# A change to a kernel

A Trainium2 kernel in raw Bass. Each change is traced through the code before it is run; then its result is given, and at the end why.

## The inputs

The reference program's inputs, by name, type and shape:

~~~text
x: float32 [6250, 256]
src: int32 [200000]
dst: int32 [200000]
edge_weight: float32 [200000]
L0_gnn_weight: float32 [256, 256]
L0_gnn_bias: float32 [256]
L0_mix_Wq: float32 [256, 256]
L0_mix_bq: float32 [256]
L0_mix_Wk: float32 [256, 256]
L0_mix_bk: float32 [256]
L0_mix_Wv: float32 [256, 256]
L0_mix_bv: float32 [256]
L0_mix_Wo: float32 [256, 256]
L0_mix_bo: float32 [256]
L0_mix_W1: float32 [256, 1024]
L0_mix_b1: float32 [1024]
L0_mix_W2: float32 [1024, 256]
L0_mix_b2: float32 [256]
L0_mix_ln1_g: float32 [256]
L0_mix_ln1_b: float32 [256]
L0_mix_ln2_g: float32 [256]
L0_mix_ln2_b: float32 [256]
L0_ffn_gamma: float32 [256]
L0_ffn_beta: float32 [256]
L0_ffn_Wr: float32 [256, 8]
L0_ffn_br: float32 [8]
L0_ffn_W1: float32 [8, 256, 512]
L0_ffn_b1: float32 [8, 512]
L0_ffn_W2: float32 [8, 512, 256]
L0_ffn_b2: float32 [8, 256]
~~~

## The kernel

This version passes the check below. Parts that the changes do not touch are left out, as marked.

~~~python
import concourse.bass as bass
from concourse import mybir
from contextlib import ExitStack
F32 = mybir.dt.float32
F32R = mybir.dt.float32r
I32 = mybir.dt.int32
U32 = mybir.dt.uint32
ALU = mybir.AluOpType
ACT = mybir.ActivationFunctionType
ds = bass.ds
P = 128
N = 6250
NE = 200000
D = 256
KC = D // P
NH = 8
DH = D // NH
FF = 1024
FC = FF // P
E = 8
H = 512
HC = H // P
EPS = 1e-5
NB = -(-N // P)
LASTN = N - (NB - 1) * P
GB = 4
FULL = NB // GB
assert NB == FULL * GB + 1
EC = -(-NE // P)
TAILE = NE - (P - 1) * EC
SH = 8
SCAT_STEPS = -(-EC // (2 * SH))
ECP = SCAT_STEPS * 2 * SH
GT = 4
GS = GT * P
NG = (P * EC + GS * NB) // GS
HALF_G = 2
GATHER_STEPS = -(-NG // (2 * HALF_G))
NG = GATHER_STEPS * 2 * HALF_G
NT = NG * GT
HT = HALF_G * GT
CARRY = 2 * HALF_G
ZERO_DMAS = 16
STATB = 7
assert NB % STATB == 0
def wait(eng, sem, value, passed=None):
    eng.wait_ge(sem, value)
def wait_apart(eng, sem, value, passed):
    eng.wait_ge(sem, value)
    eng.sem_inc(passed, 1)
class Chain:
    def __init__(self, eng, sem, passed=None):
        self.eng, self.sem, self.base, self.off, self.k, self.passed = eng, sem, 0, 0, 0, passed
    def __call__(self, ins, apart=False):
        self.k += 1
        ins.then_inc(self.sem, 1)
        (wait_apart if apart else wait)(self.eng, self.sem, self.off + (self.base + self.k), self.passed)
    def turn(self, i, per):
        self.base, self.off, self.k = self.base + self.k, i * per, 0
    def end_turn(self, per):
        assert self.k == per, (self.k, per)
    def after(self, turns, per):
        self.base, self.off, self.k = self.base + turns * per, 0, 0
def over_groups(eng, chain, per, body):
    if chain is not None:
        chain.turn(0, 0)
    with eng.Fori(0, FULL) as g:
        if chain is not None:
            chain.off, chain.k = g * per, 0
        body(g, GB)
        if chain is not None:
            chain.end_turn(per)
    if chain is not None:
        chain.after(FULL, per)
    body(FULL, 1)
LO_CREDIT, GELU_CREDIT, DOWN_CREDIT, READ_CREDIT = 2, 1, 2 * GB, GB
PREPARE_SEQ = 4 + 2 + 3 + 4 + 4
def over_pairs(eng, chain, per, body):
    assert FULL % 2 == 0
    if chain is not None:
        chain.turn(0, 0)
    with eng.Fori(0, FULL // 2 - 1) as i:
        if chain is not None:
            chain.off, chain.k = i * per, 0
        over_pairs.turn = i
        for k in range(2):
            body(i * 2 + k, k, GB, GB)
        if chain is not None:
            chain.end_turn(per)
    if chain is not None:
        chain.after(FULL // 2 - 1, per)
    body(FULL - 2, 0, GB, GB)
    body(FULL - 1, 1, GB, 1)
    body(FULL, 0, 1, 0)
def program(nc, x, src, dst, edge_weight, gnn_w, gnn_b, Wq, bq, Wk, bk, Wv, bv, Wo, bo,
            W1, b1, W2, b2, ln1_g, ln1_b, ln2_g, ln2_b, gamma, beta, Wr, br, eW1, eb1, eW2, eb2, out):
    support = nc.dram_tensor("support", (NB * P, D), F32).ap()
    slots = nc.dram_tensor("slots", (P * NT + (ECP - EC) * P, 4), F32).ap()
    xnb = nc.dram_tensor("xnb", (NB * P, D), F32).ap()
    resid = nc.dram_tensor("resid", (NB * P, D), F32).ap()
    agg = nc.dram_tensor("agg", ((NB + NG) * P, D), F32).ap()
    ctx = ExitStack()
    with ctx:
        def sem(name):
            return ctx.enter_context(nc.semaphore(name))
        def alloc(stack, name, shape, dt=F32):
            return stack.enter_context(nc.sbuf_tensor(name, shape, dt))
        ident = alloc(ctx, "ident", [P, P])
        iota_row = alloc(ctx, "iota_row", [P, P])
        ones = alloc(ctx, "ones", [P, P])
        eps_col = alloc(ctx, "eps_col", [P, 1])
        ps = [ctx.enter_context(nc.psum_tensor(f"ps{i}", [P, 512], F32)) for i in range(8)]
        early = ExitStack()
        R = alloc(early, "R", [P, NB, D])
        mv = alloc(early, "mv", [P, NB, 2])
        rstd = alloc(early, "rstd", [P, NB])
        rec = alloc(early, "rec", [P, ECP, 4])
        pos_i = alloc(early, "pos_i", [P, ECP], I32)
        cnt = alloc(early, "cnt", [P, NB])
        base = alloc(early, "base", [P, NB])
# ... lines 121 to 125 left out
        iota_g = alloc(early, "iota_g", [P, NG])
        keep = alloc(early, "keep", [P, NG])
        dest_f = alloc(early, "dest_f", [P, NG])
        dest_i = alloc(early, "dest_i", [P, NG], I32)
# ... lines 130 to 132 left out
        st_rec = [alloc(early, f"st_rec{h}", [P, SH, 4]) for h in range(2)]
        st_pos = [alloc(early, f"st_pos{h}", [P, SH], I32) for h in range(2)]
        st_tab = [alloc(early, f"st_tab{h}", [P, HT, 4]) for h in range(2)]
        big = alloc(early, "big", [P, 2, HT, D])
        rows = [big[:, h, :, :] for h in range(2)]
        uT = big[:, :, :, :].rearrange("p h t d -> p (h t d)").rearrange("p (f t) -> p f t", f=FC)
        mid = alloc(early, "mid", [P, 2, HT * P])
        hot = [mid[:, h, :].rearrange("p (t n) -> p t n", t=HT) for h in range(2)]
        xn = mid[:, 0, :].rearrange("p (t d) -> p t d", t=GB)
        xnT = mid[:, 1, :].rearrange("p (c t) -> p c t", c=KC)
        carry = alloc(early, "carry", [P, CARRY, D])
        wg_sb = alloc(early, "wg_sb", [P, KC, D])
        wkv_sb = alloc(early, "wkv_sb", [P, KC, 2 * D])
# ... lines 146 to 159 left out
        ksum = alloc(early, "ksum", [P, KC])
        ksel = alloc(early, "ksel", [P, KC, P])
        stats = alloc(early, "stats", [P, STATB, 6])
        smv = alloc(early, "smv", [P, STATB, 2])
        gmv = alloc(early, "gmv", [P, GB, 2])
        grs = alloc(early, "grs", [P, GB])
        edge = ExitStack()
        hi = alloc(edge, "hi", [P, EC])
        ea = alloc(edge, "ea", [P, EC])
        eb = alloc(edge, "eb", [P, EC])
        ec = alloc(edge, "ec", [P, EC])
        gflags = ea[:, 0:3 * NG].rearrange("p (k g) -> p k g", k=3)
        edge.close()
        qneg = alloc(early, "qneg", [P, KC, GB * P])
        qphi = alloc(early, "qphi", [P, KC, GB * P])
        attnT = alloc(early, "attnT", [P, KC, GB * P])
        h1 = alloc(early, "h1", [P, GB, D])
        tmp = alloc(early, "tmp", [P, GB, D])
# ... lines 178 to 211 left out
        consts = sem("consts")
# ... lines 213 to 225 left out
        flags_summed = sem("flags_summed")
        pos_done = sem("pos_done")
        dest_done = sem("dest_done")
# ... lines 229 to 266 left out
        mix_done = sem("mix_done")
        tab_in = [sem(f"tab_in{h}") for h in range(2)]
        gathered = [sem(f"gathered{h}") for h in range(2)]
        hot_done = [sem(f"hot_done{h}") for h in range(2)]
        summed = [sem(f"summed{h}") for h in range(2)]
        carried = sem("carried")
        agg_stored = [sem(f"agg_stored{c}") for c in range(CARRY)]
        xnb_ready = sem("xnb_ready")
        xnb_stored = sem("xnb_stored")
        resid_stored = sem("resid_stored")
        late_in = sem("late_in")
        stage_in = [sem(f"stage_in{k}") for k in range(2)]
        whi_done = sem("whi_done")
# ... lines 280 to 302 left out
        MIXW_DMAS = 18
        LATE_DMAS = 6
        block = ctx.enter_context(nc.Block())
        @block.sync
        def _(sp):
# ... lines 308 to 319 left out
                sp.dma_start(row_b[:, n, :], a.partition_broadcast(P)).then_inc(mixw_in, 16)
            sp.dma_start(bkv_b[:, 0:D], bk.partition_broadcast(P)).then_inc(mixw_in, 16)
            sp.dma_start(bkv_b[:, D:2 * D], bv.partition_broadcast(P)).then_inc(mixw_in, 16)
            with nc.allow_non_contiguous_dma(reason="bias columns, a few kilobytes"):
                sp.dma_start(bq_col[:, :], bq.rearrange("(c p) -> p c", p=P)).then_inc(mixw_in, 16)
                sp.dma_start(b1_col[:, :], b1.rearrange("(c p) -> p c", p=P)).then_inc(mixw_in, 16)
            sp.wait_ge(pos_done, 1)
            def stage(it, h):
                col = it * (2 * SH) + h * SH
                sp.dma_start(st_rec[h][:, :, :], rec[:, ds(col, SH), :]).then_inc(staged[h], 16)
                sp.dma_start(st_pos[h][:, :], pos_i[:, ds(col, SH)]).then_inc(staged[h], 16)
            for h in range(2):
                stage(0, h)
            with sp.Fori(1, SCAT_STEPS) as it:
                for h in range(2):
                    sp.wait_ge(scattered[h], it * (16 * SH))
                    stage(it, h)
            for h in range(2):
                sp.wait_ge(scattered[h], SCAT_STEPS * 16 * SH)
            table = slots[0:P * NT, :].rearrange("(p t) c -> p t c", p=P)
            def load_slots(it, h):
                sp.dma_start(st_tab[h][:, :, :], table[:, ds(it * (2 * HT) + h * HT, HT), :]).then_inc(tab_in[h], 16)
            for h in range(2):
                load_slots(0, h)
            with sp.Fori(1, GATHER_STEPS) as it:
                for h in range(2):
                    sp.wait_ge(gathered[h], it * (16 * HT))
                    sp.wait_ge(hot_done[h], it)
                    load_slots(it, h)
            sp.wait_ge(carried, NG)
            for h in range(2):
                sp.wait_ge(gathered[h], GATHER_STEPS * 16 * HT)
            for c in range(CARRY):
                sp.wait_ge(agg_stored[c], NG // CARRY * 16)
            sp.wait_ge(resid_stored, 16 * (FULL + 1))
            sp.wait_ge(xnb_stored, 16 * (FULL + 1))
            for n, a in enumerate((gamma, beta)):
                sp.dma_start(lrow_b[:, n, :], a.partition_broadcast(P)).then_inc(late_in, 16)
            sp.dma_start(br_b[:, :], br.partition_broadcast(P)).then_inc(late_in, 16)
            sp.dma_start(eb2_sb[:, :], eb2).then_inc(late_in, 16)
# ... lines 360 to 364 left out
                    sp.wait_ge(wlo_done, 2 * (e - 1) + 1)
                sp.dma_start(work[:, 2 * (e % 2), :].rearrange("p (c n) -> p c n", c=KC),
                             eW1[e, :, :].rearrange("(c p) n -> p c n", p=P)).then_inc(stage_in[e % 2], 16)
                sp.dma_start(work[:, 2 * (e % 2) + 1, :].rearrange("p (c n) -> p c n", c=HC),
                             eW2[e, :, :].rearrange("(c p) n -> p c n", p=P)).then_inc(stage_in[e % 2], 16)
            sp.wait_ge(wlo_done, 2 * E + 1)
            def store_group(g, k, nb):
                sp.wait_ge(down_read, g * (E * GB) + (E * nb + READ_CREDIT))
                if nb == GB:
                    sp.dma_start(out[ds(g * (GB * P), GB * P), :].rearrange("(t p) d -> p t d", p=P),
                                 y[k]).then_inc(out_stored[k], 16)
                else:
                    sp.dma_start(out[g * (GB * P):N, :], y[k][0:LASTN, 0, :]).then_inc(out_stored[k], 16)
            def load_group(n, k, nb, before):
                row = n * (GB * P)
                if before:
                    sp.wait_ge(zt_done, n * KC)
                for to, a in ((ag, agg), (xb, xnb)):
                    sp.dma_start(to[:, 0:nb, :], a[ds(row, nb * P), :].rearrange("(t p) d -> p t d", p=P)).then_inc(group_in[k], 16)
                if before == 2:
                    sp.wait_ge(out_stored[k], (n // 2 if isinstance(n, int) else before_pairs[0]) * 16)
                sp.dma_start(y[k][:, 0:nb, :], resid[ds(row, nb * P), :].rearrange("(t p) d -> p t d", p=P)).then_inc(group_in[k], 16)
            before_pairs = [0]
            load_group(0, 0, GB, 0)
# ... lines 389 to 398 left out
            store_group(FULL, 0, 1)
            sp.wait_ge(out_stored[0], 16 * (FULL // 2 + 1))
            sp.wait_ge(out_stored[1], 16 * (FULL // 2))
        @block.gpsimd
        def _(pool):
# ... lines 404 to 410 left out
                                   pattern=[[1, P]], channel_multiplier=-1))
            bv3 = blockones[:, :].rearrange("p (h d) -> p h d", d=DH)
            seq(pool.affine_select(out=bv3, in_=ones[:, :].rearrange("p (h d) -> p h d", d=DH), compare_op=ALU.is_ge,
                                   fill=0.0, base=0, pattern=[[-DH, P // DH], [0, DH]], channel_multiplier=1))
            pool.affine_select(out=bv3, in_=bv3, compare_op=ALU.is_ge, fill=0.0, base=DH - 1,
                               pattern=[[DH, P // DH], [0, DH]], channel_multiplier=-1).then_inc(consts, 1)
            if ECP > EC:
                pool.iota(pos_i[:, EC:ECP], [[P, ECP - EC]], base=P * NT, channel_multiplier=1).then_inc(consts, 1)
            pool.wait_ge(slots_zero, 16 * ZERO_DMAS)
            with pool.Fori(0, SCAT_STEPS) as it:
                for h in range(2):
                    wait_apart(pool, staged[h], it * 32 + 32, pool_passed)
                    for j in range(SH):
                        pool.indirect_dma_start(
                            out=slots, out_offset=bass.IndirectOffsetOnAxis(ap=st_pos[h][:, j:j + 1], axis=0),
                            in_=st_rec[h][:, j, :], in_offset=None).then_inc(scattered[h], 16)
            pool.wait_ge(sup_stored, 16 * (FULL + 1))
            def gather(it, h):
                wait_apart(pool, tab_in[h], it * 16 + 16, pool_passed)
                for j in range(HT):
                    pool.indirect_dma_start(
                        out=rows[h][:, j, :], out_offset=None, in_=support,
                        in_offset=bass.IndirectOffsetOnAxis(ap=st_tab[h][:, j, 0:1].bitcast(I32), axis=0)
                    ).then_inc(gathered[h], 16)
            pool.wait_ge(mix_done, FULL + 1)
            for h in range(2):
                gather(0, h)
            with pool.Fori(1, GATHER_STEPS) as it:
                for h in range(2):
                    pool.wait_ge(summed[h], it * HALF_G)
                    gather(it, h)
        @block.tensor
        def _(pe):
            pe.wait_ge(consts, 1)
            pe.wait_ge(counts_done, 1)
            pe.matmul(ps[6][:, 0:NB], lhsT=tri[:, :], rhs=cnt[:, :], start=True, stop=True)
            pe.matmul(ps[6][:, 64:64 + NB], lhsT=ones[:, :], rhs=cnt[:, :], start=True, stop=True)
            pe.matmul(ps[6][0:NB, 128:129], lhsT=cnt[:, :], rhs=ones[:, 0:1], start=True, stop=True).then_inc(sums_ready, 1)
            pe.wait_ge(gb_done, 1)
            pe.matmul(ps[5][0:NB, 0:1], lhsT=tri[0:NB, 0:NB], rhs=gcol[0:NB, 0:1], start=True, stop=True).then_inc(sg_ready, 1)
            pe.wait_ge(flags_done, 1)
            for k, bank in enumerate((6, 7, 5)):
                last = pe.matmul(ps[bank][:, 0:NG], lhsT=ones[0:NB, :], rhs=gflags[0:NB, k, :], start=True, stop=True)
            last.then_inc(flags_summed, 1)
            pe.wait_ge(dest_done, 1)
            def transposes(nb, source, banks, done):
                for c in range(KC):
                    for j in range(nb):
                        last = pe.transpose(ps[banks[c]][:, j * P:(j + 1) * P], source[:, j, c * P:(c + 1) * P], ident[:, :])
                last.then_inc(done, 1)
# ... lines 461 to 467 left out
                def products(j):
                    if j >= 2:
                        pe.wait_ge(kv_read, g * GB + (j - 1))
                        pe.wait_ge(sup_read, g * GB + (j - 1))
                    for c in range(KC):
                        last = pe.matmul(ps[2 + j % 2][:, :], lhsT=xnT[:, c, j * P:(j + 1) * P], rhs=wkv_sb[:, c, :],
                                         start=(c == 0), stop=(c == KC - 1))
                    last.then_inc(kv_done, 1)
                    for c in range(KC):
                        last = pe.matmul(ps[4 + j % 2 * 2][:, 0:D], lhsT=xnT[:, c, j * P:(j + 1) * P],
                                         rhs=wg_sb[:, c, :], start=(c == 0), stop=(c == KC - 1))
                    last.then_inc(sup_done, 1)
                def accumulate(j):
                    pe.wait_ge(kphi_done, g * GB + (j + 1))
                    for c in range(KC):
                        last = pe.matmul(ps[5][:, c * (P + 4):c * (P + 4) + P + 1], lhsT=kphi[0:rowsn, j % 2, c * P:(c + 1) * P],
                                         rhs=vaug[0:rowsn, j % 2, c, 0:P + 1], start=False, stop=False, skip_group_check=True)
                    last.then_inc(acc_done, 1)
# ... lines 486 to 490 left out
            over_groups(pe, None, 0, pass1)
            pe.matmul(ps[5][:, 0:2 * (P + 4)], lhsT=zeros[:, 0:P], rhs=zeros[:, 0:2 * (P + 4)], start=False, stop=True).then_inc(kvacc_done, 1)
            pe.wait_ge(kvbd_done, 1)
            def pass2(g, nb):
                T = nb * P
# ... lines 496 to 531 left out
            def sum_half(it, h, wait_free):
                pe.wait_ge(hot_done[h], it + 1)
                pe.wait_ge(gathered[h], it * (16 * HT) + 16 * HT)
                for q in range(HALF_G):
                    c = h * HALF_G + q
                    if wait_free:
                        pe.wait_ge(carried, it * CARRY + (c + 1 - CARRY))
                    for t in range(GT):
                        k = q * GT + t
                        last = pe.matmul(ps[c][:, 0:D], lhsT=hot[h][:, k, :], rhs=rows[h][:, k, :],
                                         start=(t == 0), stop=(t == GT - 1))
                    last.then_inc(summed[h], 1)
# ... lines 544 to 549 left out
            def split_product(to, a, b, first=True, last=True):
                for n, (s, m) in enumerate(((0, 0), (0, 1), (1, 0))):
                    ins = pe.matmul(to, lhsT=a(s), rhs=b(m), start=(first and n == 0), stop=(last and n == 2))
                return ins
# ... lines 554 to 586 left out
            def up(g, e, k, nb):
                T = nb * P
                for f in range(HC):
                    c = e * HC + f
                    if f == 0:
                        pe.wait_ge(gelu_done, g * (E * HC) + (c + GELU_CREDIT))
                    if f == 3:
                        pe.wait_ge(gelu_done, g * (E * HC) + (c - 2 + GELU_CREDIT))
                    for kc in range(KC):
                        last = split_product(ps[f % 3][:, 0:T], lambda s: up_w[s][:, e, kc, f * P:(f + 1) * P],
                                             lambda m: z_s[m][:, k, kc, 0:T], kc == 0, kc == KC - 1)
                    last.then_inc(up_done, 1)
            def down(g, e, nb):
                pe.wait_ge(lo_done, g * (E * HC) + (e * HC + HC + LO_CREDIT))
                for j in range(nb):
                    read = (e - 1) * nb + j + 1 if e else j + 1 - GB
                    pe.wait_ge(down_read, g * (E * GB) + (read + READ_CREDIT))
                    for f in range(HC):
                        last = split_product(ps[4 + j][:, 0:D], lambda s: hid_s[s][:, e % 2, f, j * P:(j + 1) * P],
                                             lambda m: down_w[m][:, e, f, :], f == 0, f == HC - 1)
                    last.then_inc(down_done, 1)
            def group(g, k, nb, nb_next):
                for e in range(E):
                    if e + 1 < E:
                        up(g, e + 1, k, nb)
                    elif nb_next:
                        up(g + 1, 0, 1 - k, nb_next)
                    down(g, e, nb)
                    if e == 0:
                        prepare(8, g, k, nb)
                    if nb_next:
                        prepare(e, g + 1, 1 - k, nb_next)
# ... lines 619 to 624 left out
        def _(act):
# ... lines 626 to 632 left out
            def copy_transposed(g, nb, wait, to, done):
                T = nb * P
                act.wait_ge(wait, g + 1)
                act.activation(to[:, 0, 0:T], ps[0][:, 0:T], ACT.Copy)
                act.activation(to[:, 1, 0:T], ps[1][:, 0:T], ACT.Copy).then_inc(done, 1)
            def pass1(g, nb):
                copy_transposed(g, nb, tr_done, xnT, trc_done)
                for j in range(nb):
                    n = g * GB + (j + 1)
                    act.wait_ge(kneg_done, n)
                    act.activation(kneg[:, j % 2, :], kneg[:, j % 2, :], ACT.Exp).then_inc(kexp_done, 1)
                    act.wait_ge(sup_done, n)
                    act.activation(sup_sb[:, j, :], ps[4 + j % 2 * 2][:, 0:D], ACT.Copy).then_inc(sup_read, 1)
                act.wait_ge(sup_read, g * GB + nb)
                act.dma_start(support[ds(g * (GB * P), nb * P), :].rearrange("(t p) d -> p t d", p=P),
                              sup_sb[:, 0:nb, :]).then_inc(sup_stored, 16)
                act.wait_ge(sup_stored, g * 16 + 16)
            over_groups(act, None, 0, pass1)
            def pass2(g, nb):
                T = nb * P
                copy_transposed(g, nb, tr2_done, xnT, trc2_done)
                act.wait_ge(xnb_ready, g + 1)
                act.dma_start(xnb[ds(g * (GB * P), T), :].rearrange("(t p) d -> p t d", p=P), sup_sb[:, 0:nb, :]).then_inc(xnb_stored, 16)
                for hh in range(KC):
                    act.wait_ge(qneg_done, g * KC + (hh + 1))
# ... lines 658 to 666 left out
                act.activation(grs[:, 0:nb], gmv[:, 0:nb, 1], ACT.Sqrt, bias=eps_col[:, 0:1]).then_inc(std2_done, 1)
                act.wait_ge(mix_done, g + 1)
                act.dma_start(resid[ds(g * (GB * P), T), :].rearrange("(t p) d -> p t d", p=P), h1[:, 0:nb, :]).then_inc(resid_stored, 16)
                act.wait_ge(resid_stored, g * 16 + 16)
            over_groups(act, None, 0, pass2)
            act.wait_ge(dest_done, 1)
            with act.Fori(0, GATHER_STEPS) as it:
                for c in range(CARRY):
                    where = act.value_load(dest_i[0:1, ds(it * CARRY + c, 1)], min_val=0, max_val=NB + NG - 1)
                    act.wait_ge(carried, it * CARRY + (c + 1))
                    act.dma_start(agg[ds(where * P, P), :], carry[:, c, :]).then_inc(agg_stored[c], 16)
            act.wait_ge(late_in, 16 * LATE_DMAS)
            act.activation(router_w[0][:, :, :], router_f[:, :, :], ACT.Copy).then_inc(whi_done, 1)
            for e in range(E):
                act.wait_ge(stage_in[e % 2], 32 * (e // 2 + 1))
                for n, w in enumerate((up_w, down_w)):
                    act.activation(w[0][:, e, :, :].rearrange("p c n -> p (c n)"), work[:, 2 * (e % 2) + n, :],
                                   ACT.Copy).then_inc(whi_done, 1)
            def prepare(slot, n, k, nb):
                T = nb * P
# ... lines 687 to 689 left out
                if slot in (2, 3):
                    c = slot - 2
                    act.wait_ge(zt_done, n * KC + (c + 1))
                    act.activation(z_s[0][:, k, c, 0:T], ps[3][:, 0:T], ACT.Copy).then_inc(zhi_done, 1)
                if slot == 5:
                    act.wait_ge(gap_done, n + 1)
                    act.activation(gw[:, 0:nb, 1], gw[:, 0:nb, 0], ACT.Exp).then_inc(exp_done, 1)
                if slot == 6:
                    act.wait_ge(wft_done, n + 1)
                    act.activation(wfT[:, 0:T], ps[3][0:E, 0:T], ACT.Copy).then_inc(wftc_done, 1)
            def hidden(g, e, nb):
                T = nb * P
                for f in range(HC):
# ... lines 703 to 710 left out
                    act.wait_ge(gelu_done, g * (E * HC) + (n + GELU_CREDIT))
                    act.activation(hid_s[0][:, e % 2, f, 0:T], hid[:, f % 2, 0:T], ACT.Copy).then_inc(hi_done, 1)
            def group(g, k, nb, nb_next):
                for e in range(E):
                    if e + 1 < E:
                        hidden(g, e + 1, nb)
                    elif nb_next:
                        hidden(g + 1, 0, nb_next)
                    if nb_next:
                        prepare(e, g + 1, 1 - k, nb_next)
# ... lines 721 to 725 left out
        def _(dve):
# ... lines 727 to 729 left out
            seq(dve.memset(eai[:, TAILE:EC], 0))
            dve.memset(ec[:, TAILE:EC], 0.0).then_inc(e_ready, 1)
            dve.memset(R[:, NB - 1, :], 0.0).then_inc(r_ready, 1)
            dve.memset(zeros[:, :], 0.0).then_inc(z_ready, 1)
            dve.memset(eps_col[:, :], EPS)
            dve.memset(vaug[:, :, :, P:P + 1], 1.0)
            dve.memset(carry[:, CARRY - 1, :], 0.0)
            seq(dve.memset(rec[:, :, :], 0.0))
            dve.wait_ge(edges_in, 16 * 6)
            dve.tensor_copy(out=rec[:, 0:EC, 0].bitcast(I32), in_=eai)
            seq(dve.tensor_copy(out=rec[:, 0:EC, 2], in_=ec[:, :]))
            dve.tensor_scalar(out=eai, in0=ebi, scalar1=7, scalar2=None, op0=ALU.logical_shift_right)
            seq(dve.tensor_scalar(out=eci, in0=ebi, scalar1=127, scalar2=None, op0=ALU.bitwise_and))
            dve.tensor_copy(out=hi[:, :], in_=eai)
            seq(dve.tensor_copy(out=rec[:, 0:EC, 1], in_=eci))
            dve.wait_ge(consts, 1)
            seq.turn(0, 0)
            with dve.Fori(0, NB) as b:
                seq.off, seq.k = b * 1, 0
                seq(dve.tensor_scalar(out=ea[:, :], in0=hi[:, :], scalar1=iota_row[:, ds(b, 1)], scalar2=None,
                                      op0=ALU.is_equal, op1=ALU.add, accum_out=cnt[:, ds(b, 1)]))
            seq.after(NB, 1)
            dve.sem_inc(counts_done, 1)
            dve.wait_ge(sums_ready, 1)
            def groups_of(count, out_f, out_i):
                seq(dve.tensor_scalar(out=out_i, in0=count, scalar1=float(GS - 1), scalar2=None, op0=ALU.add))
                seq(dve.tensor_scalar(out=out_i, in0=out_i, scalar1=GS.bit_length() - 1, scalar2=None, op0=ALU.logical_shift_right))
                seq(dve.tensor_scalar(out=out_f, in0=out_i, scalar1=1.0, scalar2=None, op0=ALU.max))
# ... lines 758 to 767 left out
            seq(dve.tensor_tensor(out=gcol[0:NB, 2:3], in0=gcol[0:NB, 1:2], in1=gcol[0:NB, 0:1], op=ALU.add))
            seq(dve.tensor_scalar(out=gcol[0:NB, 3:4], in0=gcol[0:NB, 2:3], scalar1=-1.0, scalar2=None, op0=ALU.add))
            for k, (col, op) in enumerate(((2, ALU.is_ge), (1, ALU.is_equal), (3, ALU.is_equal))):
                seq(dve.tensor_scalar(out=gflags[0:NB, k, :], in0=iota_g[0:NB, :], scalar1=gcol[0:NB, col:col + 1],
                                      scalar2=None, op0=op))
            dve.sem_inc(flags_done, 1)
            dve.wait_ge(flags_summed, 1)
            seq.turn(0, 0)
            with dve.Fori(0, NB) as b:
                seq.off, seq.k = b * 3, 0
                seq(dve.tensor_scalar(out=ea[:, :], in0=hi[:, :], scalar1=iota_row[:, ds(b, 1)], scalar2=None, op0=ALU.is_equal))
                seq(dve.tensor_tensor_scan(out=ec[:, :], data0=ones[:, 0:1].to_broadcast([P, EC]), data1=ea[:, :],
                                           initial=base[:, ds(b, 1)], op0=ALU.mult, op1=ALU.add), apart=True)
                seq(dve.copy_predicated(eb[:, :], eai, ec[:, :]))
            seq.after(NB, 3)
            seq(dve.tensor_copy(out=eai, in_=eb[:, :]))
            seq(dve.tensor_scalar(out=eci, in0=eai, scalar1=2, scalar2=127, op0=ALU.logical_shift_right, op1=ALU.bitwise_and))
            seq(dve.tensor_scalar(out=eb[:, :], in0=eci, scalar1=float(NT), scalar2=None, op0=ALU.mult))
            seq(dve.tensor_scalar(out=eci, in0=eai, scalar1=9, scalar2=None, op0=ALU.logical_shift_right))
            seq(dve.scalar_tensor_tensor(out=eb[:, :], in0=eci, scalar=float(GT), in1=eb[:, :], op0=ALU.mult, op1=ALU.add))
            seq(dve.tensor_scalar(out=eci, in0=eai, scalar1=3, scalar2=None, op0=ALU.bitwise_and))
            dve.wait_ge(consts, 1 + (ECP > EC))
            dve.tensor_tensor(out=pos_i[:, 0:EC], in0=eci, in1=eb[:, :], op=ALU.add).then_inc(pos_done, 1)
            dve.wait_ge(flags_summed, 1)
            dve.tensor_scalar(out=keep[:, :], in0=ps[7][:, 0:NG], scalar1=-1.0, scalar2=1.0, op0=ALU.mult, op1=ALU.add)
            seq(dve.tensor_scalar(out=iota_g[:, :], in0=iota_g[:, :], scalar1=float(NB), scalar2=None, op0=ALU.add))
            seq(dve.tensor_tensor(out=dest_f[:, :], in0=ps[6][:, 0:NG], in1=iota_g[:, :], op=ALU.subtract))
            seq(dve.tensor_tensor(out=dest_f[:, :], in0=dest_f[:, :], in1=ps[5][:, 0:NG], op=ALU.mult))
            dve.tensor_tensor(out=dest_i[:, :], in0=dest_f[:, :], in1=iota_g[:, :], op=ALU.add).then_inc(dest_done, 1)
            dve.wait_ge(x_in, 32)
            seq.turn(0, 0)
            with dve.Fori(0, NB // STATB) as t:
                seq.off, seq.k = t * 3, 0
                for j in range(STATB):
                    last = dve.bn_stats(out=stats[:, j, :], in_=R[:, ds(t * STATB + j, 1), :].rearrange("p a d -> p (a d)"))
# ... lines 803 to 811 left out
            def normalise(g, nb, to, source, dynamic):
                for j in range(nb):
                    n = g * GB + j
                    s = source[:, ds(n, 1), :].rearrange("p a d -> p (a d)") if dynamic else source[:, j, :]
                    last = dve.tensor_scalar(out=to[:, j, :], in0=s, scalar1=mv[:, ds(n, 1), 0:1].rearrange("p a d -> p (a d)"),
                                             scalar2=rstd[:, ds(n, 1)], op0=ALU.subtract, op1=ALU.mult)
                return last
            dve.wait_ge(mixw_in, 16 * MIXW_DMAS)
            def pass1(g, nb):
                normalise(g, nb, xn, R, True).then_inc(xn_done, 1)
                for j in range(nb):
                    n = g * GB + (j + 1)
# ... lines 824 to 844 left out
            def wide(row, nb):
                return row_b[:, row:row + 1, :].to_broadcast([P, nb, D])
# ... lines 847 to 868 left out
            def pass2(g, nb):
                T = nb * P
                normalise(g, nb, xn, R, True).then_inc(xn2_done, 1)
                dve.wait_ge(xn2_done, g + 1)
                dve.tensor_tensor(out=sup_sb[:, 0:nb, :], in0=xn[:, 0:nb, :], in1=wide(6, nb), op=ALU.add).then_inc(xnb_ready, 1)
# ... lines 874 to 911 left out
                seq(layer_norm(nb, tmp, (row_b[:, 4, :], row_b[:, 5, :]), lambda j: tmp[:, j, :], var2_done, std2_done, g))
                dve.tensor_tensor(out=h1[:, 0:nb, :], in0=tmp[:, 0:nb, :], in1=R[:, ds(g * GB, nb), :], op=ALU.add).then_inc(mix_done, 1)
            PASS2_SEQ = 14
            dve.wait_ge(sup_stored, 16 * (FULL + 1))
            over_groups(dve, seq, PASS2_SEQ, pass2)
            dve.wait_ge(mix_done, FULL + 1)
            def select(it, h, wait_free):
                dve.wait_ge(tab_in[h], it * 16 + 16)
                if wait_free:
                    dve.wait_ge(summed[h], it * HALF_G)
                for k in range(HT):
                    last = dve.tensor_scalar(out=hot[h][:, k, :], in0=iota_row[:, :], scalar1=st_tab[h][:, k, 1:2],
                                             scalar2=st_tab[h][:, k, 2:3], op0=ALU.is_equal, op1=ALU.mult)
                last.then_inc(hot_done[h], 1)
            def carry_on(it, h, wait_stored):
                for q in range(HALF_G):
                    c = h * HALF_G + q
                    dve.wait_ge(summed[h], it * HALF_G + (q + 1))
                    if wait_stored:
                        dve.wait_ge(agg_stored[c], it * 16)
                    dve.scalar_tensor_tensor(out=carry[:, c, :], in0=carry[:, (c - 1) % CARRY, :],
                                             scalar=keep[:, ds(it * CARRY + c, 1)], in1=ps[c][:, 0:D],
                                             op0=ALU.mult, op1=ALU.add).then_inc(carried, 1)
                    dve.wait_ge(carried, it * CARRY + (c + 1))
            def step(it, stored_before, stored):
                select(it, 0, True)
                carry_on(it - 1, 1, stored_before)
                select(it, 1, True)
                carry_on(it, 0, stored)
            select(0, 0, False)
            select(0, 1, False)
            carry_on(0, 0, False)
            step(1, False, True)
            with dve.Fori(2, GATHER_STEPS) as it:
                step(it, True, True)
# ... lines 947 to 952 left out
            dve.tensor_tensor(out=router_w[1][:, :, :], in0=router_f[:, :, :], in1=router_w[0][:, :, :].bitcast(F32),
                              op=ALU.subtract).then_inc(wlo_done, 1)
            for e in range(E):
                for n, w in enumerate((up_w, down_w)):
                    dve.wait_ge(whi_done, 2 * e + n + 2)
                    dve.tensor_tensor(out=w[1][:, e, :, :].rearrange("p c n -> p (c n)"), in0=work[:, 2 * (e % 2) + n, :],
                                      in1=w[0][:, e, :, :].rearrange("p c n -> p (c n)").bitcast(F32),
                                      op=ALU.subtract).then_inc(wlo_done, 1)
            def prepare(slot, n, k, nb, pair):
                T = nb * P
                if slot == 0:
# ... lines 964 to 973 left out
                    dve.tensor_scalar(out=lrs[:, 0:nb], in0=lmv[:, 0:nb, 1], scalar1=1.0 + EPS, scalar2=EPS * EPS,
                                      op0=ALU.mult, op1=ALU.add).then_inc(var_t, 1)
                if slot == 1:
                    dve.wait_ge(std_t, n + 1)
# ... lines 978 to 986 left out
                if slot in (2, 3):
                    c = slot - 2
                    dve.wait_ge(zhi_done, n * KC + (c + 1))
                    dve.tensor_tensor(out=z_s[1][:, k, c, 0:T], in0=ps[3][:, 0:T], in1=z_s[0][:, k, c, 0:T].bitcast(F32),
                                      op=ALU.subtract).then_inc(zlo_done, 1)
                if slot == 4:
                    dve.wait_ge(logit_done, n + 1)
# ... lines 994 to 1000 left out
                    seq(last)
                    dve.tensor_tensor(out=gw[:, 0:nb, 0], in0=top[:, 0:nb, 1], in1=top[:, 0:nb, 0], op=ALU.subtract).then_inc(gap_done, 1)
                if slot == 5:
                    seq(dve.tensor_copy(out=topf[:, 0:nb, :], in_=topi[:, 0:nb, 0:2]))
# ... lines 1005 to 1024 left out
            def low_parts(g, e, nb):
                for f in range(HC):
                    dve.wait_ge(hi_done, g * (E * HC) + (e * HC + f + 1))
                    dve.tensor_tensor(out=hid_s[1][:, e % 2, f, 0:nb * P], in0=hid[:, f % 2, 0:nb * P],
                                      in1=hid_s[0][:, e % 2, f, 0:nb * P].bitcast(F32), op=ALU.subtract).then_inc(lo_done, 1)
            def add_expert(g, e, k, nb):
                for j in range(nb):
                    n = e * nb + j + 1
                    dve.wait_ge(down_done, g * (E * GB) + (n + DOWN_CREDIT))
                    if e:
                        dve.wait_ge(down_read, g * (E * GB) + (n - nb + READ_CREDIT))
                    dve.scalar_tensor_tensor(out=y[k][:, j, :], in0=ps[4 + j][:, 0:D], scalar=wfull[k][:, j, e:e + 1],
                                             in1=y[k][:, j, :], op0=ALU.mult, op1=ALU.add).then_inc(down_read, 1)
# ... lines 1038 to 1054 left out
_OUT = ("out", (N, D))
_NAMES = ["x", "src", "dst", "edge_weight", "L0_gnn_weight", "L0_gnn_bias", "L0_mix_Wq", "L0_mix_bq", "L0_mix_Wk",
# ... lines 1057 to 1059 left out
def kernel(**inputs):
# ... lines 1061 to 1065 left out
    for name in _NAMES:
        a = np.ascontiguousarray(inputs[name])
        arrays["in_" + name] = a
        args.append(nc.dram_tensor("in_" + name, a.shape, mybir.dt.from_np(a.dtype), kind="ExternalInput").ap())
    out = nc.dram_tensor(_OUT[0], _OUT[1], F32, kind="ExternalOutput").ap()
# ... lines 1071 to 1074 left out
~~~

## The check

Each version is built for the chip and then run in the instruction-level simulator with its race detector on. The run must end, and the outputs must be finite and agree with the reference within bounds. A version can fail by a data race, a semaphore race, a deadlock, NaN or inf, wrong values, a read of memory that it has not written, or a refusal by the build. The simulator fills memory that was never written with NaN and refuses most reads of bytes that still belong to an earlier tile.

## Change 1, to the kernel above

~~~diff
--- before.py
+++ after.py
@@ -31,15 +31,20 @@
 SH = 8
 SCAT_STEPS = -(-EC // (2 * SH))
 ECP = SCAT_STEPS * 2 * SH
-GT = 4
+PARTS = 7
+PART_STEPS = SCAT_STEPS // PARTS
+PC = ECP // PARTS
+assert SCAT_STEPS == PARTS * PART_STEPS and ECP - PC < EC
+GT = 2
 GS = GT * P
 NG = (P * EC + GS * NB) // GS
-HALF_G = 2
+HALF_G = 4
 GATHER_STEPS = -(-NG // (2 * HALF_G))
 NG = GATHER_STEPS * 2 * HALF_G
 NT = NG * GT
 HT = HALF_G * GT
 CARRY = 2 * HALF_G
+assert NG % 2 == 0 and NG // 2 <= 512
 ZERO_DMAS = 16
 STATB = 7
 assert NB % STATB == 0
@@ -98,7 +103,7 @@
     slots = nc.dram_tensor("slots", (P * NT + (ECP - EC) * P, 4), F32).ap()
     xnb = nc.dram_tensor("xnb", (NB * P, D), F32).ap()
     resid = nc.dram_tensor("resid", (NB * P, D), F32).ap()
-    agg = nc.dram_tensor("agg", ((NB + NG) * P, D), F32).ap()
+    agg = nc.dram_tensor("agg", (NB * P, D), F32).ap()
     ctx = ExitStack()
     with ctx:
         def sem(name):
@@ -111,7 +116,7 @@
         eps_col = alloc(ctx, "eps_col", [P, 1])
         ps = [ctx.enter_context(nc.psum_tensor(f"ps{i}", [P, 512], F32)) for i in range(8)]
         early = ExitStack()
-        R = alloc(early, "R", [P, NB, D])
+        R = alloc(early, "R", [P, NB + 1, D])
         mv = alloc(early, "mv", [P, NB, 2])
         rstd = alloc(early, "rstd", [P, NB])
         rec = alloc(early, "rec", [P, ECP, 4])
@@ -136,6 +141,7 @@
         big = alloc(early, "big", [P, 2, HT, D])
         rows = [big[:, h, :, :] for h in range(2)]
         uT = big[:, :, :, :].rearrange("p h t d -> p (h t d)").rearrange("p (f t) -> p f t", f=FC)
+        gflags = big[:, :, :, :].rearrange("p h t d -> p (h t d)")[:, 0:3 * NG].rearrange("p (k g) -> p k g", k=3)
         mid = alloc(early, "mid", [P, 2, HT * P])
         hot = [mid[:, h, :].rearrange("p (t n) -> p t n", t=HT) for h in range(2)]
         xn = mid[:, 0, :].rearrange("p (t d) -> p t d", t=GB)
@@ -163,12 +169,12 @@
         smv = alloc(early, "smv", [P, STATB, 2])
         gmv = alloc(early, "gmv", [P, GB, 2])
         grs = alloc(early, "grs", [P, GB])
+        pads = alloc(early, "pads", [P, ECP - EC], I32)
         edge = ExitStack()
-        hi = alloc(edge, "hi", [P, EC])
+        hi = alloc(edge, "hi", [P, ECP])
         ea = alloc(edge, "ea", [P, EC])
         eb = alloc(edge, "eb", [P, EC])
         ec = alloc(edge, "ec", [P, EC])
-        gflags = ea[:, 0:3 * NG].rearrange("p (k g) -> p k g", k=3)
         edge.close()
         qneg = alloc(early, "qneg", [P, KC, GB * P])
         qphi = alloc(early, "qphi", [P, KC, GB * P])
@@ -270,7 +276,8 @@
         hot_done = [sem(f"hot_done{h}") for h in range(2)]
         summed = [sem(f"summed{h}") for h in range(2)]
         carried = sem("carried")
-        agg_stored = [sem(f"agg_stored{c}") for c in range(CARRY)]
+        sum_kept = sem("sum_kept")
+        agg_stored = [sem(f"agg_stored{k}") for k in range(2)]
         xnb_ready = sem("xnb_ready")
         xnb_stored = sem("xnb_stored")
         resid_stored = sem("resid_stored")
@@ -323,17 +330,26 @@
             with nc.allow_non_contiguous_dma(reason="bias columns, a few kilobytes"):
                 sp.dma_start(bq_col[:, :], bq.rearrange("(c p) -> p c", p=P)).then_inc(mixw_in, 16)
                 sp.dma_start(b1_col[:, :], b1.rearrange("(c p) -> p c", p=P)).then_inc(mixw_in, 16)
-            sp.wait_ge(pos_done, 1)
             def stage(it, h):
                 col = it * (2 * SH) + h * SH
                 sp.dma_start(st_rec[h][:, :, :], rec[:, ds(col, SH), :]).then_inc(staged[h], 16)
                 sp.dma_start(st_pos[h][:, :], pos_i[:, ds(col, SH)]).then_inc(staged[h], 16)
-            for h in range(2):
-                stage(0, h)
-            with sp.Fori(1, SCAT_STEPS) as it:
+            def restage(it):
                 for h in range(2):
                     sp.wait_ge(scattered[h], it * (16 * SH))
                     stage(it, h)
+            sp.wait_ge(pos_done, 1)
+            for h in range(2):
+                stage(0, h)
+            with sp.Fori(1, PART_STEPS) as it:
+                restage(it)
+            with sp.Fori(1, PARTS - 1) as part:
+                with sp.Fori(0, PART_STEPS) as it:
+                    sp.wait_ge(pos_done, part + 1)
+                    restage(part * PART_STEPS + it)
+            sp.wait_ge(pos_done, PARTS + 1)
+            with sp.Fori(SCAT_STEPS - PART_STEPS, SCAT_STEPS) as it:
+                restage(it)
             for h in range(2):
                 sp.wait_ge(scattered[h], SCAT_STEPS * 16 * SH)
             table = slots[0:P * NT, :].rearrange("(p t) c -> p t c", p=P)
@@ -349,8 +365,10 @@
             sp.wait_ge(carried, NG)
             for h in range(2):
                 sp.wait_ge(gathered[h], GATHER_STEPS * 16 * HT)
-            for c in range(CARRY):
-                sp.wait_ge(agg_stored[c], NG // CARRY * 16)
+            sp.wait_ge(sum_kept, NG)
+            FIRST = 2 * GB
+            for k, (lo, hi_) in enumerate(((0, FIRST), (FIRST, NB))):
+                sp.dma_start(agg[lo * P:hi_ * P, :].rearrange("(t p) d -> p t d", p=P), R[:, lo:hi_, :]).then_inc(agg_stored[k], 16)
             sp.wait_ge(resid_stored, 16 * (FULL + 1))
             sp.wait_ge(xnb_stored, 16 * (FULL + 1))
             for n, a in enumerate((gamma, beta)):
@@ -368,6 +386,8 @@
                 sp.dma_start(work[:, 2 * (e % 2) + 1, :].rearrange("p (c n) -> p c n", c=HC),
                              eW2[e, :, :].rearrange("(c p) n -> p c n", p=P)).then_inc(stage_in[e % 2], 16)
             sp.wait_ge(wlo_done, 2 * E + 1)
+            for k in range(2):
+                sp.wait_ge(agg_stored[k], 16)
             def store_group(g, k, nb):
                 sp.wait_ge(down_read, g * (E * GB) + (E * nb + READ_CREDIT))
                 if nb == GB:
@@ -414,8 +434,7 @@
                                    fill=0.0, base=0, pattern=[[-DH, P // DH], [0, DH]], channel_multiplier=1))
             pool.affine_select(out=bv3, in_=bv3, compare_op=ALU.is_ge, fill=0.0, base=DH - 1,
                                pattern=[[DH, P // DH], [0, DH]], channel_multiplier=-1).then_inc(consts, 1)
-            if ECP > EC:
-                pool.iota(pos_i[:, EC:ECP], [[P, ECP - EC]], base=P * NT, channel_multiplier=1).then_inc(consts, 1)
+            pool.iota(pads[:, :], [[P, ECP - EC]], base=P * NT, channel_multiplier=1).then_inc(consts, 1)
             pool.wait_ge(slots_zero, 16 * ZERO_DMAS)
             with pool.Fori(0, SCAT_STEPS) as it:
                 for h in range(2):
@@ -449,8 +468,10 @@
             pe.wait_ge(gb_done, 1)
             pe.matmul(ps[5][0:NB, 0:1], lhsT=tri[0:NB, 0:NB], rhs=gcol[0:NB, 0:1], start=True, stop=True).then_inc(sg_ready, 1)
             pe.wait_ge(flags_done, 1)
-            for k, bank in enumerate((6, 7, 5)):
-                last = pe.matmul(ps[bank][:, 0:NG], lhsT=ones[0:NB, :], rhs=gflags[0:NB, k, :], start=True, stop=True)
+            for k in range(3):
+                for half in range(2):
+                    last = pe.matmul(ps[2 * k + half][:, 0:NG // 2], lhsT=ones[0:NB, :],
+                                     rhs=gflags[0:NB, k, half * (NG // 2):(half + 1) * (NG // 2)], start=True, stop=True)
             last.then_inc(flags_summed, 1)
             pe.wait_ge(dest_done, 1)
             def transposes(nb, source, banks, done):
@@ -670,11 +691,13 @@
                 act.wait_ge(resid_stored, g * 16 + 16)
             over_groups(act, None, 0, pass2)
             act.wait_ge(dest_done, 1)
+            act.wait_ge(mix_done, FULL + 1)
             with act.Fori(0, GATHER_STEPS) as it:
                 for c in range(CARRY):
-                    where = act.value_load(dest_i[0:1, ds(it * CARRY + c, 1)], min_val=0, max_val=NB + NG - 1)
+                    where = act.value_load(dest_i[0:1, ds(it * CARRY + c, 1)], min_val=0, max_val=NB)
                     act.wait_ge(carried, it * CARRY + (c + 1))
-                    act.dma_start(agg[ds(where * P, P), :], carry[:, c, :]).then_inc(agg_stored[c], 16)
+                    act.activation(R[:, ds(where, 1), :].rearrange("p a d -> p (a d)"), carry[:, c, :],
+                                   ACT.Copy).then_inc(sum_kept, 1)
             act.wait_ge(late_in, 16 * LATE_DMAS)
             act.activation(router_w[0][:, :, :], router_f[:, :, :], ACT.Copy).then_inc(whi_done, 1)
             for e in range(E):
@@ -734,19 +757,20 @@
             dve.memset(eps_col[:, :], EPS)
             dve.memset(vaug[:, :, :, P:P + 1], 1.0)
             dve.memset(carry[:, CARRY - 1, :], 0.0)
+            dve.memset(hi[:, EC:ECP], 0.0)
             seq(dve.memset(rec[:, :, :], 0.0))
             dve.wait_ge(edges_in, 16 * 6)
             dve.tensor_copy(out=rec[:, 0:EC, 0].bitcast(I32), in_=eai)
             seq(dve.tensor_copy(out=rec[:, 0:EC, 2], in_=ec[:, :]))
             dve.tensor_scalar(out=eai, in0=ebi, scalar1=7, scalar2=None, op0=ALU.logical_shift_right)
             seq(dve.tensor_scalar(out=eci, in0=ebi, scalar1=127, scalar2=None, op0=ALU.bitwise_and))
-            dve.tensor_copy(out=hi[:, :], in_=eai)
+            dve.tensor_copy(out=hi[:, 0:EC], in_=eai)
             seq(dve.tensor_copy(out=rec[:, 0:EC, 1], in_=eci))
             dve.wait_ge(consts, 1)
             seq.turn(0, 0)
             with dve.Fori(0, NB) as b:
                 seq.off, seq.k = b * 1, 0
-                seq(dve.tensor_scalar(out=ea[:, :], in0=hi[:, :], scalar1=iota_row[:, ds(b, 1)], scalar2=None,
+                seq(dve.tensor_scalar(out=ea[:, :], in0=hi[:, 0:EC], scalar1=iota_row[:, ds(b, 1)], scalar2=None,
                                       op0=ALU.is_equal, op1=ALU.add, accum_out=cnt[:, ds(b, 1)]))
             seq.after(NB, 1)
             dve.sem_inc(counts_done, 1)
@@ -771,29 +795,42 @@
                 seq(dve.tensor_scalar(out=gflags[0:NB, k, :], in0=iota_g[0:NB, :], scalar1=gcol[0:NB, col:col + 1],
                                       scalar2=None, op0=op))
             dve.sem_inc(flags_done, 1)
+            mask, count, slot = ea[:, 0:PC], ec[:, 0:PC], eb[:, 0:PC]
+            mask_i, slot_i, low_i = eai[:, 0:PC], eai[:, 0:PC], eci[:, 0:PC]
+            SHIFT = GT.bit_length() - 1
+            PART_SEQ = NB * 4 + 6
+            seq.turn(0, 0)
+            dve.wait_ge(consts, 2)
+            with dve.Fori(0, PARTS) as part:
+                with dve.Fori(0, NB) as b:
+                    seq.off, seq.k = part * PART_SEQ + b * 4, 0
+                    seq(dve.tensor_scalar(out=mask, in0=hi[:, ds(part * PC, PC)], scalar1=iota_row[:, ds(b, 1)],
+                                          scalar2=None, op0=ALU.is_equal))
+                    seq(dve.tensor_tensor_scan(out=count, data0=ones[:, 0:1].to_broadcast([P, PC]), data1=mask,
+                                               initial=base[:, ds(b, 1)], op0=ALU.mult, op1=ALU.add), apart=True)
+                    seq(dve.copy_predicated(slot, mask_i, count))
+                    seq(dve.tensor_scalar(out=base[:, ds(b, 1)], in0=count[:, PC - 1:PC], scalar1=0.0, scalar2=None, op0=ALU.add))
+                seq.off, seq.k = part * PART_SEQ + NB * 4, 0
+                seq(dve.tensor_copy(out=slot_i, in_=slot))
+                seq(dve.tensor_scalar(out=low_i, in0=slot_i, scalar1=SHIFT, scalar2=P - 1, op0=ALU.logical_shift_right,
+                                      op1=ALU.bitwise_and))
+                seq(dve.tensor_scalar(out=slot, in0=low_i, scalar1=float(NT), scalar2=None, op0=ALU.mult))
+                seq(dve.tensor_scalar(out=low_i, in0=slot_i, scalar1=GS.bit_length() - 1, scalar2=None,
+                                      op0=ALU.logical_shift_right))
+                seq(dve.scalar_tensor_tensor(out=slot, in0=low_i, scalar=float(GT), in1=slot, op0=ALU.mult, op1=ALU.add))
+                seq(dve.tensor_scalar(out=low_i, in0=slot_i, scalar1=GT - 1, scalar2=None, op0=ALU.bitwise_and))
+                dve.tensor_tensor(out=pos_i[:, ds(part * PC, PC)], in0=low_i, in1=slot, op=ALU.add).then_inc(pos_done, 1)
+            seq.after(PARTS, PART_SEQ)
+            dve.wait_ge(pos_done, PARTS)
+            dve.tensor_copy(out=pos_i[:, EC:ECP], in_=pads[:, :]).then_inc(pos_done, 1)
             dve.wait_ge(flags_summed, 1)
-            seq.turn(0, 0)
-            with dve.Fori(0, NB) as b:
-                seq.off, seq.k = b * 3, 0
-                seq(dve.tensor_scalar(out=ea[:, :], in0=hi[:, :], scalar1=iota_row[:, ds(b, 1)], scalar2=None, op0=ALU.is_equal))
-                seq(dve.tensor_tensor_scan(out=ec[:, :], data0=ones[:, 0:1].to_broadcast([P, EC]), data1=ea[:, :],
-                                           initial=base[:, ds(b, 1)], op0=ALU.mult, op1=ALU.add), apart=True)
-                seq(dve.copy_predicated(eb[:, :], eai, ec[:, :]))
-            seq.after(NB, 3)
-            seq(dve.tensor_copy(out=eai, in_=eb[:, :]))
-            seq(dve.tensor_scalar(out=eci, in0=eai, scalar1=2, scalar2=127, op0=ALU.logical_shift_right, op1=ALU.bitwise_and))
-            seq(dve.tensor_scalar(out=eb[:, :], in0=eci, scalar1=float(NT), scalar2=None, op0=ALU.mult))
-            seq(dve.tensor_scalar(out=eci, in0=eai, scalar1=9, scalar2=None, op0=ALU.logical_shift_right))
-            seq(dve.scalar_tensor_tensor(out=eb[:, :], in0=eci, scalar=float(GT), in1=eb[:, :], op0=ALU.mult, op1=ALU.add))
-            seq(dve.tensor_scalar(out=eci, in0=eai, scalar1=3, scalar2=None, op0=ALU.bitwise_and))
-            dve.wait_ge(consts, 1 + (ECP > EC))
-            dve.tensor_tensor(out=pos_i[:, 0:EC], in0=eci, in1=eb[:, :], op=ALU.add).then_inc(pos_done, 1)
-            dve.wait_ge(flags_summed, 1)
-            dve.tensor_scalar(out=keep[:, :], in0=ps[7][:, 0:NG], scalar1=-1.0, scalar2=1.0, op0=ALU.mult, op1=ALU.add)
-            seq(dve.tensor_scalar(out=iota_g[:, :], in0=iota_g[:, :], scalar1=float(NB), scalar2=None, op0=ALU.add))
-            seq(dve.tensor_tensor(out=dest_f[:, :], in0=ps[6][:, 0:NG], in1=iota_g[:, :], op=ALU.subtract))
-            seq(dve.tensor_tensor(out=dest_f[:, :], in0=dest_f[:, :], in1=ps[5][:, 0:NG], op=ALU.mult))
-            dve.tensor_tensor(out=dest_i[:, :], in0=dest_f[:, :], in1=iota_g[:, :], op=ALU.add).then_inc(dest_done, 1)
+            for half in range(2):
+                cols = slice(half * (NG // 2), (half + 1) * (NG // 2))
+                bucket, is_first, is_last = [ps[2 * k + half][:, 0:NG // 2] for k in (0, 1, 2)]
+                dve.tensor_scalar(out=keep[:, cols], in0=is_first, scalar1=-1.0, scalar2=1.0, op0=ALU.mult, op1=ALU.add)
+                seq(dve.tensor_scalar(out=dest_f[:, cols], in0=bucket, scalar1=-float(NB), scalar2=None, op0=ALU.add))
+                seq(dve.tensor_tensor(out=dest_f[:, cols], in0=dest_f[:, cols], in1=is_last, op=ALU.mult))
+            dve.tensor_scalar(out=dest_i[:, :], in0=dest_f[:, :], scalar1=float(NB), scalar2=None, op0=ALU.add).then_inc(dest_done, 1)
             dve.wait_ge(x_in, 32)
             seq.turn(0, 0)
             with dve.Fori(0, NB // STATB) as t:
@@ -923,21 +960,21 @@
                     last = dve.tensor_scalar(out=hot[h][:, k, :], in0=iota_row[:, :], scalar1=st_tab[h][:, k, 1:2],
                                              scalar2=st_tab[h][:, k, 2:3], op0=ALU.is_equal, op1=ALU.mult)
                 last.then_inc(hot_done[h], 1)
-            def carry_on(it, h, wait_stored):
+            def carry_on(it, h, wait_kept):
                 for q in range(HALF_G):
                     c = h * HALF_G + q
                     dve.wait_ge(summed[h], it * HALF_G + (q + 1))
-                    if wait_stored:
-                        dve.wait_ge(agg_stored[c], it * 16)
+                    if wait_kept:
+                        dve.wait_ge(sum_kept, it * CARRY + (c + 1 - CARRY))
                     dve.scalar_tensor_tensor(out=carry[:, c, :], in0=carry[:, (c - 1) % CARRY, :],
                                              scalar=keep[:, ds(it * CARRY + c, 1)], in1=ps[c][:, 0:D],
                                              op0=ALU.mult, op1=ALU.add).then_inc(carried, 1)
                     dve.wait_ge(carried, it * CARRY + (c + 1))
-            def step(it, stored_before, stored):
+            def step(it, kept_before, kept):
                 select(it, 0, True)
-                carry_on(it - 1, 1, stored_before)
+                carry_on(it - 1, 1, kept_before)
                 select(it, 1, True)
-                carry_on(it, 0, stored)
+                carry_on(it, 0, kept)
             select(0, 0, False)
             select(0, 1, False)
             carry_on(0, 0, False)
~~~

### Trace

1. The diff, in order.
- Constants: PARTS, PART_STEPS and PC are new; GT 4→2, HALF_G 2→4.
- `agg` shrinks to NB*P rows; `R` gets NB+1 blocks.
- `gflags` moves from `ea` to `big`; `pads` is new; `hi` widens to ECP.
- Semaphores: `sum_kept` is new, and `agg_stored` becomes two.
- SP: staging is split by `pos_done`, two stores R→agg are added, and the waits on them stand after `wlo_done`.
- Pool: iota writes `pads`.
- PE: flag sums go into banks 0..5.
- ACT: copies carry→R by a loaded index.
- DVE: `hi` tail memset, positions in 7 parts, new `dest_i`, and `carry_on` waits on `sum_kept`.

2. Constants. EC=1563, SCAT_STEPS=98, ECP=1568, PART_STEPS=14, PC=224. 7*14=98 and 1568-224=1344<1563, so the first assert holds. GS=256 and (200064+12544)//256=830, so GATHER_STEPS=104, NG=832, NT=1664, HT=8, CARRY=8. NG//2=416 fp32 is 1664 bytes, inside one 2 KiB bank.

3. Space. R grows 1024 bytes, four NG arrays 4*392*4=6272, carry 4096, and pads and hi about 40: near 11.4 KB. Allocations in lines 121-125, 130-132, 146-159 and 178-211 are left out, so no total can be formed. `gflags` needs 3*832*4=9984 bytes; `ea` had 6252 and `big` has 16384, so it fits.

4. Does `gflags` in `big` meet another user? DVE writes it before `flags_done`, and PE reads it before `flags_summed`. `rows` are gathered after `mix_done`. `uT` belongs to pass2, which on DVE comes after `dve.wait_ge(flags_summed, 1)`. The source of the `slots_zero` DMAs is in a left-out part. No conflict is printed.

5. Position loop. Part 0 reads hi columns 0..223, part 3 672..895, part 6 1344..1567. Columns 1563..1567 are zeroed by `dve.memset(hi[:, EC:ECP], 0.0)`, so they match bucket 0. Every column matches exactly one bucket, so `copy_predicated` overwrites the whole `slot` in each part and leaves nothing stale. The pads stand after the real edges, so their counts disturb none. `base` takes `count[:, PC-1:PC]`, the running count, for the next part.

6. Do the chain counts fit? The inner body has 4 seq calls, 49*4=196, and the tail has 6, so PART_SEQ=202. Offsets are part*202+b*4, then part*202+196, and `after(7, 202)` closes them. The unchained `pos_i` write reads `ec` and `eb`. The next part first writes `ea`, waits for it, and only then writes `ec`. ScalarE/VectorE queues are strict FIFO, so that read has finished by then.

7. Bit arithmetic. Slot s gives partition (s>>1)&127, group s>>8 and t=s&1. The position is p*1664+group*2+t, the layout of `"(p t) c -> p t c"`. The largest is 212991, below 2^24, so fp32 is exact.

8. Staging. Steps 0..13 follow pos_done≥1, middle part 3 waits for 4 and runs 42..55, part 5 waits for 6. Steps 84..97 wait for 8, the seven parts plus the pads copy. That copy comes after `dve.wait_ge(pos_done, PARTS)` and after `consts`≥2, so `pads` is written. Stage DMAs read columns of finished parts while DVE writes later ones. `restage` keeps the `scattered` waits: step 1 needs 128 and step 97 needs 12416. All close.

9. Flag banks. Sets are (0,1), (2,3), (4,5). Bank 5 held the group sum; DVE needs it to form the flags, and PE waits for `flags_done`. Transposes into banks 0 and 1 follow `dest_done`. Each DVE op takes one PSUM tensor, so the rule against two PSUM inputs is kept. dest=(bucket-49)*last+49: a last group gets its bucket, any other gets 49. `max_val=NB` and R's 50 blocks agree.

10. Summing uses ps[0..7]. Half 1 takes c=4..7. PE waits `carried` ≥ it*8+c+1-8, the DVE read of that same bank one turn before; it=1, c=0 needs 1. The first matmuls need `gathered`, which needs mix_done=13, so pass2's readers on DVE are past. `summed` rises 4 per turn, and both pool and DVE wait it*HALF_G.

11. Carry. carry[7] is zeroed and serves as predecessor of c=0. At it=1, c=0 DVE waits sum_kept≥1, the ACT read of carry[0]; at it=103, c=7 it waits 824. ACT waits carried≥n, which never needs a later sum_kept. No cycle.

12. R as target. ACT waits `mix_done` 13, whose incrementing instruction is the last R reader. Real blocks are written once. Block 49 is written repeatedly by non-last groups with no wait on ACT's own completion. Is that an unordered write pair? One engine with a strict FIFO issues both, each is a plain overwrite, and no instruction reads block 49. The pages warn of same-engine read-after-write; the Trainium skill does not say a write after a write needs a semaphore. A small risk stays.

13. Removed waits. `agg_stored[c]` before the late loads protected `carry` and `agg`. `sum_kept`≥832 now covers `carry` and R's writes. Groups read agg after `sp.wait_ge(agg_stored[k], 16)` for both halves, before `load_group(0, ...)`. Blocks 0..7 and 8..48 cover all 49, so agg is fully written.

14. Do late buffers lie on R while those stores read it? `lrow_b`, `br_b`, `eb2_sb` and the expert weights are written before the agg_stored wait. If one of them overlaps R's 51200 bytes, the store and the load may race. The placement is in lines 178-211, left out and unchanged. The wait stands just before the group loads into `ag`, `xb` and `y`, which suits the plain DRAM dependence. The printed lines do not decide it.

15. Weighing. Positions, counts, banks, semaphores and indices close. The riskiest new access is the R→agg store beside the late loads. What is printed closes only its DRAM side, through `sp.wait_ge(agg_stored[k], 16)`; the SBUF side rests on an unseen layout. A failure, if one comes, would first be a data race there, then one on block 49, then lack of space. No printed line establishes a fault, so the forecast is a pass with moderate confidence.

Verdict before the run: it passes the check (chance of passing: 62 in 100).

### Result

The version failed with a data race.

~~~text
RaceCondition: Single-core race (core 0)
WRITE(R) without proper synchronization with prior op WRITE(R) which is Activation instruction #389, but this WRITE is only synchronized with Activation instructions through #387.
Prior Instruction I-4355 : ACT Activation out=[dt.float32@R_set:R[Activation_tmp_4353][[12800, 128], [1, 256]]] in=[dt.float32@carry_set:[[2048, 128], [1, 256]], 0, 1, 0] func=ActivationFunctionType.Copy  update:S[sum_kept]++1
Current Instruction I-4378 : ACT Activation out=[dt.float32@R_set:R[Activation_tmp_4376][[12800, 128], [1, 256]]] in=[dt.float32@carry_set+256:[[2048, 128], [1, 256]], 0, 1, 0] func=ActivationFunctionType.Copy  update:S[sum_kept]++1
~~~

## Trying a fix

Step 12 found this pair: repeated writes to block 49 with no wait on ACT's own completion. I-4355 (#389) copies `carry` slot 0, I-4378 slot 1; the latter is ordered only through #387. The repair makes ACT wait on `sum_kept` after each copy, before the next R write.

~~~diff
--- before.py
+++ after.py
@@ -699,4 +699,5 @@
                     act.activation(R[:, ds(where, 1), :].rearrange("p a d -> p (a d)"), carry[:, c, :],
                                    ACT.Copy).then_inc(sum_kept, 1)
+                    act.wait_ge(sum_kept, it * CARRY + (c + 1))
             act.wait_ge(late_in, 16 * LATE_DMAS)
             act.activation(router_w[0][:, :, :], router_f[:, :, :], ACT.Copy).then_inc(whi_done, 1)
~~~

Each copy raises `sum_kept` to `it * CARRY + (c + 1)`, and ACT now waits for exactly that count, across turns too, ending at 832. Only the preceding copy has to finish, so no cycle arises. No space is added. The main remaining risk is a late buffer, placed by left-out lines, lying on `R` during the stores to `agg`. Chance of passing: 87 in 100.

The patched version passed the check.

The pass confirms that waiting on `sum_kept` after each copy cures the race; the patched version was not run on a chip. Copies into different real blocks now also finish one by one, so the overlap between consecutive copies, and between a copy and the next `value_load`, is given up. The wait after the last copy orders no further R write. Since nothing reads block 49, the wait gives the order that the check asks for and changes no output. The late-buffer risk in the forecast did not show. No other printed place needs the mend.

## Why change 1 failed

The race detector applies the deciding rule: two overlapping SBUF writes by ScalarE need a completion wait or an explicit drain between them, beyond queue order. The rule is not one for every write: the matmuls that accumulate into one PSUM bank in this kernel pass without such a wait. Before the change a group that is not last stored to its own `agg` block, `iota_g` plus NB, so no two stores met. The message does not print the loaded index; that both copies went to block 49 is inferred from the new formula for `dest_i`, the only one that sends several groups to one block.

On a chip no output would change: real blocks are written once, and `R[:, lo:hi_, :]` ends at NB, so block 49 is never read.

The trace in hindsight. Step 12 found the exact pair and closed it with "One engine with a strict FIFO issues both, each is a plain overwrite". It took queue order as the order the race detector wants. The code showed the need: `Chain` makes DVE wait for its own increments, while the new ACT loop had no wait on `sum_kept`. That nobody reads block 49 settles the values, not the check.

Step 15 ranked the R stores beside the late loads first. The failing run settles nothing there, but the patched version keeps the same SP order and passed. The step also said "No printed line establishes a fault", which is false: the printed ACT loop and the formula for `dest_i` establish one. The recounted figures (NG 832, 392 more columns, PART_SEQ 202, position 212991) hold.

To carry over. When a change lets SBUF writes of one engine overlap, for instance by folding separate destinations into one dummy block written through a register index, check that a completion wait, direct or through another engine, or an explicit drain orders each pair that can overlap, even if nothing reads the bytes; this simulator's race detector did not accept ScalarE's queue order between them.
